# Self-attention and feed-forward overlap: per-tile stages split and reordered, with projection and gate/up filler work rotated over four PSUM banks

A Trainium2 kernel in Tile, reviewed for correctness before it was run.

## The reference

~~~python
import numpy as np
import jax
import jax.numpy as jnp
def _softmax(x, axis=-1):
    return jax.nn.softmax(x, axis=axis)
def _gelu(x):
    return jax.nn.gelu(x, approximate=True)
def _silu(x):
    return jax.nn.silu(x)
def _sigmoid(x):
    return jax.nn.sigmoid(x)
def _layernorm(x, axis=-1, eps=1e-05):
    m = jnp.mean(x, axis=axis, keepdims=True)
    v = jnp.var(x, axis=axis, keepdims=True)
    return (x - m) / jnp.sqrt(v + eps)
def _scatter_add(tgt, idx, src, axis=0):
    return tgt.at[idx].add(src)
def _segment_sum(src, seg, n):
    return jax.ops.segment_sum(src, seg, n)
kernel_name = 'mk_perceiver_d1_seqx_r4_2cb2ee'
def setup_inputs(seed: int=0):
    np.random.seed(seed)
    _w = jnp.asarray
    def _rec_inputs():
        import jax
        import jax.numpy as jnp
        _rk = jax.random.key(seed)
        x = 7.22e-05 + 1 * jax.random.normal(jax.random.fold_in(_rk, 1), (16, 64, 1024), jnp.float32)
        _lenS = 64 - jax.random.randint(jax.random.fold_in(_rk, 7), (16,), 0, max(1, 64 // 4) + 1, jnp.int32)
        _lenS2 = 1024 - jax.random.randint(jax.random.fold_in(_rk, 8), (16,), 0, max(1, 1024 // 4) + 1, jnp.int32)
        _ctx_4096P = jax.random.normal(jax.random.fold_in(_rk, 11), (16, 16, 1024), jnp.float32)
        _ctx_4096c = jax.random.dirichlet(jax.random.fold_in(_rk, 511), 0.3 * jnp.ones((16,), jnp.float32), (16, 1024))
        _ctx_4096t = jnp.einsum('bsk,bkd->bsd', _ctx_4096c, _ctx_4096P)
        _ctx_4096t = _ctx_4096t * jax.lax.rsqrt(jnp.mean(jnp.square(_ctx_4096t)) + 1e-12) * 0.953939
        ctx_4096 = 4.13588e-05 + 0.999923 * (_ctx_4096t + 0.3 * jax.random.normal(jax.random.fold_in(_rk, 611), (16, 1024, 1024), jnp.float32))
        return (x, ctx_4096)
    x, ctx_4096 = _rec_inputs()
    def _L0_xattn_setup():
        import jax, jax.numpy as jnp
        import numpy as np
        DIM = 1024
        NUM_HEADS = 32
        NUM_KV_HEADS = 8
        HEAD_DIM = DIM // NUM_HEADS
        KV_DIM = DIM // (NUM_HEADS // NUM_KV_HEADS)
        B, S = (1, 512)
        key = jax.random.key(seed)
        ks = jax.random.split(key, 7)
        w_scale = DIM ** (-0.5)
        return {'query': jax.random.normal(ks[0], (B, S, DIM), jnp.float32), 'key': jax.random.normal(ks[1], (B, S, DIM), jnp.float32), 'value': jax.random.normal(ks[2], (B, S, DIM), jnp.float32), 'Wq': jax.random.normal(ks[3], (DIM, DIM), jnp.float32) * w_scale, 'Wk': jax.random.normal(ks[4], (DIM, KV_DIM), jnp.float32) * w_scale, 'Wv': jax.random.normal(ks[5], (DIM, KV_DIM), jnp.float32) * w_scale, 'Wo': jax.random.normal(ks[6], (DIM, DIM), jnp.float32) * w_scale}
    _L0_xattn_all = _L0_xattn_setup()
    _L0_xattn_in = {k: v for k, v in _L0_xattn_all.items() if k in ('Wq', 'Wk', 'Wv', 'Wo')}
    del _L0_xattn_all
    def _L0_attn_setup():
        import jax, jax.numpy as jnp
        import numpy as np
        EMBED = 1024
        H = 32
        KV = 8
        D = EMBED // H
        REP = H // KV
        def _rope(t, cos, sin):
            t = t.reshape(*t.shape[:-1], 2, D // 2)
            t1, t2 = (t[..., 0, :], t[..., 1, :])
            return jnp.concatenate([t1 * cos - t2 * sin, t1 * sin + t2 * cos], axis=-1)
        key = jax.random.key(seed)
        ks = jax.random.split(key, 7)
        B, S = (1, 512)
        x = jax.random.normal(ks[0], (B, S, EMBED), dtype=jnp.float32)
        wq = jax.random.normal(ks[1], (EMBED, EMBED), dtype=jnp.float32) * 0.02
        bq = jax.random.normal(ks[2], (EMBED,), dtype=jnp.float32) * 0.02
        wk = jax.random.normal(ks[3], (EMBED, KV * D), dtype=jnp.float32) * 0.02
        bk = jax.random.normal(ks[4], (KV * D,), dtype=jnp.float32) * 0.02
        wv = jax.random.normal(ks[5], (EMBED, KV * D), dtype=jnp.float32) * 0.02
        bv = jax.random.normal(ks[6], (KV * D,), dtype=jnp.float32) * 0.02
        return {'x': x, 'wq': wq, 'bq': bq, 'wk': wk, 'bk': bk, 'wv': wv, 'bv': bv}
    _L0_attn_all = _L0_attn_setup()
    _L0_attn_in = {k: v for k, v in _L0_attn_all.items() if k in ('wq', 'bq', 'wk', 'bk', 'wv', 'bv')}
    del _L0_attn_all
    def _L0_ffn_setup():
        import jax, jax.numpy as jnp
        import numpy as np
        import math
        SQRT7 = math.sqrt(7.0)
        EPS = 1e-05
        def int4_quant(x):
            beta = jnp.mean(jnp.abs(x), axis=-1, keepdims=True)
            x_q = jnp.clip(jnp.round(x * SQRT7 / (beta + EPS)), -8, 7)
            return x_q * (beta * SQRT7) / SQRT7
        def int8_quant(x):
            gamma = jnp.max(jnp.abs(x), axis=-1, keepdims=True)
            x_q = jnp.clip(jnp.round(x * 127.0 / (gamma + EPS)), -128, 127)
            return x_q * gamma / 127.0
        def bitlinear(x, w, scale):
            w_mean = jnp.mean(jnp.abs(w))
            w_q = jnp.clip(jnp.round(w / (w_mean + EPS)), -1.0, 1.0)
            w_eff = w_q * w_mean * scale
            return jnp.einsum('...i,oi->...o', x, w_eff)
        key = jax.random.key(seed)
        ks = jax.random.split(key, 4)
        H, I = (1024, 2752)
        B, S = (2, 512)
        x = jax.random.normal(ks[0], (B, S, H), dtype=jnp.float32)
        w_gate = jax.random.uniform(ks[1], (I, H), jnp.float32, -1.0, 1.0) / np.sqrt(H)
        w_up = jax.random.uniform(ks[2], (I, H), jnp.float32, -1.0, 1.0) / np.sqrt(H)
        w_down = jax.random.uniform(ks[3], (H, I), jnp.float32, -1.0, 1.0) / np.sqrt(I)
        ones = jnp.ones((1,), jnp.float32)
        return {'x': x, 'w_gate': w_gate, 'w_up': w_up, 'w_down': w_down, 's_gate': ones, 's_up': ones, 's_down': ones}
    _L0_ffn_all = _L0_ffn_setup()
    _L0_ffn_in = {k: v for k, v in _L0_ffn_all.items() if k in ('w_gate', 'w_up', 'w_down', 's_gate', 's_up', 's_down')}
    del _L0_ffn_all
    return {'x': x, 'ctx_4096': ctx_4096, 'L0_xattn_Wq': _L0_xattn_in['Wq'], 'L0_xattn_Wk': _L0_xattn_in['Wk'], 'L0_xattn_Wv': _L0_xattn_in['Wv'], 'L0_xattn_Wo': _L0_xattn_in['Wo'], 'L0_attn_wq': _L0_attn_in['wq'], 'L0_attn_bq': _L0_attn_in['bq'], 'L0_attn_wk': _L0_attn_in['wk'], 'L0_attn_bk': _L0_attn_in['bk'], 'L0_attn_wv': _L0_attn_in['wv'], 'L0_attn_bv': _L0_attn_in['bv'], 'L0_ffn_w_gate': _L0_ffn_in['w_gate'], 'L0_ffn_w_up': _L0_ffn_in['w_up'], 'L0_ffn_w_down': _L0_ffn_in['w_down'], 'L0_ffn_s_gate': _L0_ffn_in['s_gate'], 'L0_ffn_s_up': _L0_ffn_in['s_up'], 'L0_ffn_s_down': _L0_ffn_in['s_down']}
def reference(x, ctx_4096, L0_xattn_Wq, L0_xattn_Wk, L0_xattn_Wv, L0_xattn_Wo, L0_attn_wq, L0_attn_bq, L0_attn_wk, L0_attn_bk, L0_attn_wv, L0_attn_bv, L0_ffn_w_gate, L0_ffn_w_up, L0_ffn_w_down, L0_ffn_s_gate, L0_ffn_s_up, L0_ffn_s_down):
    import jax
    import jax.numpy as jnp
    def _L0_xattn_ref(query, key, value, Wq, Wk, Wv, Wo):
        import jax, jax.numpy as jnp
        import numpy as np
        DIM = 1024
        NUM_HEADS = 32
        NUM_KV_HEADS = 8
        HEAD_DIM = DIM // NUM_HEADS
        KV_DIM = DIM // (NUM_HEADS // NUM_KV_HEADS)
        B, S = (1, 512)
        b, sq, _ = query.shape
        _, sk, _ = key.shape
        rep = NUM_HEADS // NUM_KV_HEADS
        q = (query @ Wq).reshape(b, sq, NUM_HEADS, HEAD_DIM).transpose(0, 2, 1, 3)
        k = (key @ Wk).reshape(b, sk, NUM_KV_HEADS, HEAD_DIM).transpose(0, 2, 1, 3)
        v = (value @ Wv).reshape(b, sk, NUM_KV_HEADS, HEAD_DIM).transpose(0, 2, 1, 3)
        k = jnp.repeat(k, rep, axis=1)
        v = jnp.repeat(v, rep, axis=1)
        scale = HEAD_DIM ** (-0.5)
        scores = jnp.einsum('bhqd,bhkd->bhqk', q, k) * scale
        probs = jax.nn.softmax(scores, axis=-1)
        out = jnp.einsum('bhqk,bhkd->bhqd', probs, v)
        out = out.transpose(0, 2, 1, 3).reshape(b, sq, DIM)
        return out @ Wo
    def _L0_attn_ref(x, wq, bq, wk, bk, wv, bv):
        import jax, jax.numpy as jnp
        import numpy as np
        EMBED = 1024
        H = 32
        KV = 8
        D = EMBED // H
        REP = H // KV
        def _rope(t, cos, sin):
            t = t.reshape(*t.shape[:-1], 2, D // 2)
            t1, t2 = (t[..., 0, :], t[..., 1, :])
            return jnp.concatenate([t1 * cos - t2 * sin, t1 * sin + t2 * cos], axis=-1)
        B, S, E = x.shape
        xq = (x @ wq + bq).reshape(B, S, H, D)
        xk = (x @ wk + bk).reshape(B, S, KV, D)
        xv = (x @ wv + bv).reshape(B, S, KV, D)
        inv_freq = 1.0 / 10000.0 ** (jnp.arange(0, D, 2, dtype=jnp.float32) / D)
        ang = jnp.arange(S, dtype=jnp.float32)[:, None] * inv_freq[None, :]
        cos, sin = (jnp.cos(ang)[:, None, :], jnp.sin(ang)[:, None, :])
        q = _rope(xq, cos, sin)
        k = _rope(xk, cos, sin)
        k = jnp.repeat(k, REP, axis=2)
        v = jnp.repeat(xv, REP, axis=2)
        scores = jnp.einsum('bqhd,bkhd->bhqk', q, k) / jnp.sqrt(jnp.float32(D))
        probs = jax.nn.softmax(scores.astype(jnp.float32), axis=-1)
        out = jnp.einsum('bhqk,bkhd->bqhd', probs, v).reshape(B, S, E)
        return out
    def _L0_ffn_ref(x, w_gate, w_up, w_down, s_gate, s_up, s_down):
        import jax, jax.numpy as jnp
        import numpy as np
        import math
        SQRT7 = math.sqrt(7.0)
        EPS = 1e-05
        def int4_quant(x):
            beta = jnp.mean(jnp.abs(x), axis=-1, keepdims=True)
            x_q = jnp.clip(jnp.round(x * SQRT7 / (beta + EPS)), -8, 7)
            return x_q * (beta * SQRT7) / SQRT7
        def int8_quant(x):
            gamma = jnp.max(jnp.abs(x), axis=-1, keepdims=True)
            x_q = jnp.clip(jnp.round(x * 127.0 / (gamma + EPS)), -128, 127)
            return x_q * gamma / 127.0
        def bitlinear(x, w, scale):
            w_mean = jnp.mean(jnp.abs(w))
            w_q = jnp.clip(jnp.round(w / (w_mean + EPS)), -1.0, 1.0)
            w_eff = w_q * w_mean * scale
            return jnp.einsum('...i,oi->...o', x, w_eff)
        xq = int4_quant(x)
        gate = bitlinear(xq, w_gate, s_gate)
        up = bitlinear(xq, w_up, s_up)
        gate = jnp.square(jax.nn.relu(gate))
        inter = int8_quant(up * gate)
        return bitlinear(inter, w_down, s_down)
    x = x + _L0_xattn_ref(_layernorm(x, axis=-1), ctx_4096, ctx_4096, L0_xattn_Wq, L0_xattn_Wk, L0_xattn_Wv, L0_xattn_Wo)
    x = x + _L0_attn_ref(_layernorm(x, axis=-1), L0_attn_wq, L0_attn_bq, L0_attn_wk, L0_attn_bk, L0_attn_wv, L0_attn_bv)
    x = x + _L0_ffn_ref(_layernorm(x, axis=-1), L0_ffn_w_gate, L0_ffn_w_up, L0_ffn_w_down, L0_ffn_s_gate, L0_ffn_s_up, L0_ffn_s_down)
    return x
_drawn_inputs = setup_inputs
def setup_inputs(seed=0):
    import zlib
    import numpy as np
    out = dict(_drawn_inputs(seed))
    spreads = {}
    factors = {'L0_attn_bq': 3.548, 'L0_attn_bk': 4.228}
    for name, (base, spread) in spreads.items():
        noise = np.random.default_rng([zlib.crc32(name.encode()), seed]).standard_normal(out[name].shape)
        drawn = base * np.exp(spread * noise) if base else spread * noise
        out[name] = jnp.asarray(drawn.astype(out[name].dtype))
    for name, factor in factors.items():
        out[name] = (out[name] * factor).astype(out[name].dtype)
    return out
~~~

## The kernel before

This version passed the check below.

Parts that the change does not touch are left out, as marked.

~~~python
import math
from contextlib import ExitStack
import numpy as np
import concourse.bass as bass
import concourse.tile as tile
from concourse import bass_isa, mybir
from concourse.masks import make_identity
from concourse._compat import with_exitstack
F32 = mybir.dt.float32
BF = mybir.dt.bfloat16
F8 = mybir.dt.float8e4
AF = mybir.ActivationFunctionType
ALU = mybir.AluOpType
AX = mybir.AxisListType
PSUM = bass.MemoryType.PSUM
DRAM = bass.MemoryType.DRAM
P = 128
DIM = 1024
B = 16
NQ = 64
NK = 1024
NT = B * NQ // P
KC = DIM // P
HD = 32
KVD = 256
INTER = 2752
NCH = 8
CW = INTER // NCH
NIC = (INTER + P - 1) // P
LAST = INTER - (NIC - 1) * P
NW = INTER * DIM
EPS = 1e-5
SCALE = HD ** -0.5
SQRT7 = math.sqrt(7.0)
MAGIC = 12582912.0
ARENA = 201.125
# ... lines 37 to 49 left out
    bv: bass.AP,
    wg: bass.AP,
    wu: bass.AP,
    wd: bass.AP,
    sg: bass.AP,
    su: bass.AP,
    sd: bass.AP,
    rope: bass.AP,
    out: bass.AP,
):
    nc = tc.nc
    const = ctx.enter_context(tc.tile_pool(name="const", bufs=1))
    small = ctx.enter_context(tc.tile_pool(name="small", bufs=6))
    arenap = ctx.enter_context(tc.tile_pool(name="arena", bufs=1))
    ps_t = ctx.enter_context(tc.tile_pool(name="ps_t", bufs=1, space=PSUM))
    ps_m = ctx.enter_context(tc.tile_pool(name="ps_m", bufs=1, space=PSUM))
    ps_w_closed = ExitStack()
    ps_w = ps_w_closed.enter_context(tc.tile_pool(name="ps_w", bufs=1, space=PSUM))
    turns = {"t": 0, "m": 0}
    def t_tile(shape, dtype, name, n=None):
        turns["t"] ^= 1
        n = turns["t"] if n is None else n
        return ps_t.tile(shape, dtype, tag=f"t{n}", name=name)
    def m_tile(name):
        turns["m"] ^= 1
        return ps_m.tile([P, 512], F32, tag=f"m{turns['m']}", name=name)
    def bank(n, name):
        if n == 2:
            return t_tile([P, 512], F32, name, 1)
        return ps_m.tile([P, 512], F32, tag=f"m{n}", name=name)
    arena = arenap.tile([P, int(ARENA * 256)], F32, name="arena")
    def place(kb, shape, dtype=F32):
        first, n = round(kb * 256), math.prod(shape) * mybir.dt.size(dtype)
        a = arena[:, first : first + (n + 3) // 4]
        if dtype != F32:
            a = a.bitcast(dtype)
        a = a[:, : math.prod(shape)]
        if len(shape) > 1:
            names = [f"a{i}" for i in range(len(shape))]
            sizes = dict(zip(names[1:], shape[1:]))
            a = a.rearrange(f"p ({' '.join(names)}) -> p {' '.join(names)}", **sizes)
        return a
    class Ring:
        def __init__(self, *kbs):
            self.kbs, self.n = kbs, 0
# ... lines 95 to 98 left out
    ident = const.tile([P, P], F32, name="ident")
    make_identity(nc, ident)
    ident_b = const.tile([P, P], BF, name="ident_b")
    neg_half = const.tile([P, 1], F32, name="neg_half")
    nc.gpsimd.memset(neg_half, -0.5)
    ones = const.tile([P, HD], F32, name="ones")
    nc.vector.memset(ones, 1.0)
    pick = const.tile([P, 2, HD], F32, name="pick")
# ... lines 107 to 109 left out
    minus = const.tile([P, P], BF, name="minus")
    nc.vector.memset(minus, -1.0)
    bq_sb = const.tile([P, 8], F32, name="bq_sb")
    bk_sb = const.tile([P, 2], F32, name="bk_sb")
    asum = const.tile([P, 3, 2 * NCH], F32, name="asum")
    tot = const.tile([P, 3], F32, name="tot")
    wmean = const.tile([P, 3], F32, name="wmean")
    inverse = const.tile([P, 3], F32, name="inverse")
    magic = const.tile([P, 2], F32, name="magic")
    for i, c in enumerate((MAGIC, -MAGIC)):
        nc.vector.memset(magic[:, i : i + 1], c)
    wscale = const.tile([P, 3], F32, name="wscale")
    beta = const.tile([P, NT], F32, name="beta")
    cgate = const.tile([P, NT], F32, name="cgate")
    cup = const.tile([P, NT], F32, name="cup")
    dram = ctx.enter_context(tc.tile_pool(name="dram", bufs=1, space=DRAM))
    ternary = [
        [dram.tile([P, INTER], F8, name=f"ternary{m}_{c}") for c in range(NCH)] for m in range(2)
    ]
    ternary_d = dram.tile([NCH, P, INTER], F8, name="ternary2")
    ternary.append([ternary_d[c] for c in range(NCH)])
    spilled = [dram.tile([P, DIM], F32, name=f"spilled{t}") for t in range(NT)]
    results = [dram.tile([P, DIM], F32, name=f"results{t}") for t in range(NT - 2)]
    tops2 = [dram.tile([2, 2048], F32, name=f"tops2_{i}") for i in range(2)]
    tops = [dram.tile([1, 1024], F32, name=f"tops{i}") for i in range(2)]
    def layernorm(dst, src, name):
        made = []
        return [
            lambda: made.append(layernorm_scale(src, name)),
            lambda: nc.vector.tensor_scalar(
                dst, src, made[0][0][:, 0:1], made[0][1], ALU.subtract, ALU.mult
            ),
        ]
    def layernorm_scale(src, name):
        stats = small.tile([P, 2, 6], F32, tag="stats", name=f"st_{name}")
        for i in range(2):
            nc.vector.bn_stats(stats[:, i, :], src[:, bass.ts(i, 512)])
        mv = small.tile([P, 2], F32, tag="mv", name=f"mv_{name}")
        nc.vector.bn_aggr(mv, stats.rearrange("p a b -> p (a b)"))
        ve = small.tile([P, 1], F32, tag="ve", name=f"ve_{name}")
        nc.vector.tensor_scalar_add(ve, mv[:, 1:2], EPS)
        rstd = small.tile([P, 1], F32, tag="rstd", name=f"rs_{name}")
        nc.gpsimd.tensor_tensor(rstd, ve, neg_half, ALU.pow)
        return mv, rstd
    early = [place(16 * half, [4, 2, 2, 4, NQ]) for half in range(2)]
    two_tiles = [place(4 * i, [2, 2, 4 * NQ]) for i in range(2)]
    two_outputs = [place(4 * i, [2, 4, 2, NQ]) for i in range(2)]
    outputs = [place(8 + 4 * t if t < 6 else 4 * (t - 6), [2, 4, P]) for t in range(NT)]
    qa = [place(16 * g, [B * 4 * NQ]) for g in range(2)]
    queries = [a.rearrange("p (b r q) -> p b r q", r=4, q=NQ) for a in qa]
# ... lines 160 to 177 left out
    def load(src):
        st = stream.next([KC, 512])
        nc.sync.dma_start(st, src)
        return st
    def load_queries(st, src, engine, pieces):
        n = 4 // pieces
        for i in range(pieces):
            engine.dma_start(st[:, i * n : (i + 1) * n], src[:, i * n : (i + 1) * n])
        return st
    def matmul_steps(out, lhsT, rhs, done, pieces=2):
        made = []
        def piece(i):
            if i == 0:
                made.append(out())
            for k in range(i * KC // pieces, (i + 1) * KC // pieces):
                nc.tensor.matmul(
                    made[0], lhsT=lhsT(k), rhs=rhs(k), start=(k == 0), stop=(k == KC - 1)
# ... lines 195 to 229 left out
    def transpose1(t):
        cols = bass.ts(t % 4, P)
        dst = [a[:, :, cols] for a in n1T[t // 4]]
        transposed(dst, n1s[t], f"n1p_{t}", tt_tile, ("act", "act"))
    def query(half, g, r, xT):
        dst = early[half][:, :, g, :, r, :]
        return matmul_steps(
# ... lines 237 to 291 left out
    def project_fast(b):
# ... lines 293 to 303 left out
        def product(name, n, weights, what, done, first=True):
            def piece(i):
                if i == 0 and first:
                    held[n] = bank(n, f"{name}_{b}")
# ... lines 308 to 319 left out
        def values(h, kts, n):
            def piece(i):
                if i == 0:
                    held[n] = bank(n, f"v_{b}_{h}_{kts[0]}")
# ... lines 324 to 338 left out
        def copy(out):
            return lambda ps: nc.scalar.copy(out, ps)
        def after_z7(ps):
            nc.vector.tensor_tensor(k21, ps, k12, ALU.subtract)
            nc.gpsimd.tensor_tensor(k22, k21, k22, ALU.subtract)
# ... lines 344 to 364 left out
    def project_first(kT, v):
        keys = [m_tile(f"k_first_{g}") for g in range(2)]
        vs = [ps_w.tile([P, 2, 2, 256], F32, tag=f"w{h}", name=f"v_first_{h}") for h in range(2)]
# ... lines 368 to 389 left out
    HALF = INTER // 2
# ... lines 391 to 428 left out
    def in_parts(to, m):
        rest = small.tile([P, 32], F32, tag="rest")
# ... lines 431 to 435 left out
    class Unit:
# ... lines 437 to 439 left out
        def by_key(self, i):
            ws = [
                ps_w.tile([P, 2, 2, 256], F32, tag=f"w{h}", name=f"t_{self.n}_{i}_{h}")
# ... lines 443 to 456 left out
            for turn in range(2):
# ... lines 458 to 461 left out
                if i == 0:
                    nc.vector.tensor_reduce(m, w.rearrange("p j a c -> p j c a"), AX.X, ALU.max)
                else:
                    for a in range(2):
                        nc.vector.tensor_tensor(m, w[:, :, a], m, ALU.max)
        def reduce(self):
            nc.vector.transpose(blocks, most)
            top = small.tile([P, HD], F32, tag="top", name=f"top_{self.n}")
            nc.vector.tensor_reduce(
                top, blocks.rearrange("p (b k) -> p b k", k=HD), AX.X, ALU.max
            )
            for i in range(4):
                nc.vector.transpose(quarters[0:HD, i, :], top[bass.ts(i, HD), :])
            nc.vector.tensor_reduce(
                turned_top[0:HD], quarters[0:HD].rearrange("p i q -> p q i"), AX.X, ALU.max
            )
        def spread(self):
            row = tops[self.n % 2]
            nc.sync.dma_start(row.rearrange("o (n c) -> (o n) c", n=HD), turned_top[0:HD])
            nc.sync.dma_start(shift_by, tops[self.n % 2].to_broadcast([P, 1024]))
        def exponentials(self, i):
            pt = self.pts[i]
            by = shift_by.rearrange("p (j c) -> p j c", j=4)[:, :, None, :]
            nc.vector.tensor_tensor(pt, pt, by.to_broadcast([P, 4, 2, 256]), ALU.subtract)
            nc.scalar.activation(pt, pt, AF.Exp)
        def sums(self, i):
            pt = self.pts[i]
            if i == 0:
                nc.gpsimd.tensor_tensor(acc, pt[:, :, 0], pt[:, :, 1], ALU.add)
            else:
                for a in range(2):
                    nc.gpsimd.tensor_tensor(acc, acc, pt[:, :, a], ALU.add)
        def values(self, waves):
            if waves[0] == 0:
                self.po = t_tile([P, 512], F32, f"o_{self.n}", 0)
            for i in waves:
                for a in range(2):
                    kt = i * 2 + a
                    for jj in range(4):
# ... lines 501 to 506 left out
                        )
        def finish(self):
            for jj in range(4):
                nc.tensor.matmul(
# ... lines 511 to 516 left out
        def quotients(self):
# ... lines 518 to 520 left out
            if self.b % 2 == 0:
                nc.vector.tensor_tensor(aside[self.g], self.po[:, 0:256], rs, ALU.mult)
            else:
                nc.vector.tensor_tensor(
                    view[:, :, 1, :], split(self.po[:, 0:256]), split(rs), ALU.mult
# ... lines 526 to 528 left out
    def project_out(t, h):
        cols = bass.ts(h, 512)
        return matmul_steps(
            lambda: m_tile(f"wo_{t}_{h}"),
            lambda k: outputs[t][:, k // 4, k % 4, :],
            lambda k: wos[h][:, k, :],
            lambda ps: nc.vector.tensor_tensor(xs[t][:, cols], ps, xs[t][:, cols], ALU.add),
            pieces=4,
        )
    n2T = [[place(kb, [4, 512]) for kb in kbs] for kbs in ((136, 144), (48, 56))]
# ... lines 539 to 543 left out
    sS = place(156, [4, 2, NQ])
    shift2, blocks2 = place(158, [2048]), place(158, [2048])
    quarters2 = place(198, [4, 2, HD])
    turned2 = place(199, [4, HD])
# ... lines 548 to 555 left out
    def norm2(t):
        n2s[t] = n2_ring.next([DIM])
        for step in layernorm(n2s[t], xs[t], f"n2_{t}"):
            step()
    def transpose2(t, tile):
        half, tl = t // 4, t % 4
        cols = bass.ts(tl, P)
        transposed([a[:, :, cols] for a in n2T[half]], n2s[t], f"n2p_{t}", tile, ("act", "dve"))
    def rotary(dst, ps, bias):
        split = lambda a: a.rearrange("p (b q) -> p b q", q=NQ)
        cos, sin = (
            rope_sb[:, None, i * NQ : (i + 1) * NQ].to_broadcast([P, 8, NQ]) for i in range(2)
        )
        biased, turned = biased_ring.next([512]), turned_ring.next([512])
        nc.scalar.activation(biased, ps, AF.Identity, bias=bias)
        nc.vector.stream_shuffle(turned, biased, swap)
        nc.vector.tensor_tensor(split(turned), split(turned), sin, ALU.mult)
        nc.gpsimd.tensor_tensor(split(biased), split(biased), cos, ALU.mult)
        nc.gpsimd.tensor_tensor(dst, split(biased), split(turned), ALU.add)
    def project2(half):
        bs = slice(half * 8, half * 8 + 8)
        def chunk(name, dst, w, col, bias):
            return matmul_steps(
                lambda: m_tile(f"{name}_{half}"),
                lambda k: w(k, col),
                lambda k: n2T[half][k // 4][:, k % 4, :],
                lambda ps: rotary(dst, ps, bias),
            )
        def values(tl):
            ps = m_tile(f"v2_{half}_{tl}")
            for k in range(KC):
                nc.tensor.matmul(
                    ps[:, :KVD],
                    lhsT=n2T[half][k // 4][:, k % 4, bass.ts(tl, P)],
                    rhs=wkvs2[:, k, KVD:],
                    start=(k == 0),
                    stop=(k == KC - 1),
                )
            nc.vector.tensor_tensor(v2[:, half * 4 + tl, :], ps[:, :KVD], bv_sb, ALU.add)
        steps = []
        kv_weight = lambda k, g: wkvs2[:, k, bass.ts(g, P)]
        for g in range(2):
            steps += chunk(f"k2_{g}", kT2[:, g, bs, :], kv_weight, g, bk_sb[:, g : g + 1])
        steps += [lambda tl=tl: values(tl) for tl in range(4)]
        for g in range(2):
            for r in range(4):
                n = g * 4 + r
                steps += chunk(
# ... lines 604 to 610 left out
    class Tile2:
        def __init__(self, t, w):
            self.t, self.w = t, w
        def by_key(self):
            t = self.t
            s = self.w.rearrange("p j (g c) -> p j g c", g=2)
            for g in range(2):
                for b2 in range(2):
                    for jj in range(4):
                        rows = bass.ts(jj, HD)
                        b = 2 * t + b2
                        nc.tensor.matmul(
                            s[bass.ts(b2, NQ), jj, g, :],
                            lhsT=kT2[rows, g, b, :],
                            rhs=qa[g][rows, bass.ts(b, 256)],
                            start=True,
                            stop=True,
                        )
            self.p = p2_ring.next([4, 2, 256])
            flat = self.p.rearrange("p j g c -> p (j g c)")
            top = small.tile([P, 2 * HD], F32, tag="top2", name=f"top2_{t}")
            for i in range(2):
                cols = bass.ts(i, 1024)
                nc.scalar.copy(
                    flat[:, cols], self.w[:, 2 * i : 2 * i + 2].rearrange("p j c -> p (j c)")
                )
                nc.vector.transpose(blocks2[:, cols], flat[:, cols])
                nc.vector.tensor_reduce(
                    top[:, bass.ts(i, HD)],
                    blocks2[:, cols].rearrange("p (b k) -> p b k", k=HD),
                    AX.X,
                    ALU.max,
                )
            for q in range(4):
                for i in range(2):
                    nc.vector.transpose(
                        quarters2[0:HD, q // 2 * 2 + i, q % 2, :],
                        top[bass.ts(q, HD), bass.ts(i, HD)],
                    )
            nc.vector.tensor_reduce(
                turned2[0:HD], quarters2[0:HD].rearrange("p n q c -> p n c q"), AX.X, ALU.max
            )
            rows = tops2[t % 2]
            nc.sync.dma_start(
                rows.rearrange("b (i p c) -> p (b i) c", i=2, c=HD), turned2[0:HD]
            )
            for b2 in range(2):
                nc.sync.dma_start(
                    shift2[bass.ts(b2, NQ)], rows[b2 : b2 + 1].to_broadcast([NQ, 2048])
                )
        def exponentials(self):
            flat = self.p.rearrange("p j g c -> p (j g c)")
            nc.vector.tensor_tensor(flat, flat, shift2, ALU.subtract)
            nc.scalar.activation(flat, flat, AF.Exp, scale=SCALE)
        def values(self):
            t, p, w = self.t, self.p, self.w
            for g in range(2):
                for jj in range(4):
                    for b2 in range(2):
                        rows = bass.ts(b2, NQ)
                        nc.tensor.matmul(
                            w[bass.ts(jj, HD), b2, bass.ts(g, 256)],
                            lhsT=v2[rows, t, bass.ts(g * 4 + jj, HD)],
                            rhs=p[rows, jj, g, :],
                            start=True,
                            stop=True,
                        )
            for g in range(2):
                for jj in range(4):
                    for b2 in range(2):
                        rows = bass.ts(b2, NQ)
                        nc.tensor.matmul(
                            w[bass.ts(jj, HD), 2 + b2, 0:256],
                            lhsT=pick[rows, g, :],
                            rhs=p[rows, jj, g, :],
                            start=(g == 0),
                            stop=(g == 1),
# ... lines 688 to 696 left out
        def finish(self):
            t, w = self.t, self.w
            flat = lambda a: a.rearrange("p b q -> p (b q)")
            for r in range(4):
                nc.tensor.transpose(w[:, 2, bass.ts(r, P)], flat(sS[:, r]), ident)
            for g in range(2):
                for r in range(4):
                    nc.tensor.transpose(w[:, g, bass.ts(r, P)], flat(oS[:, g, r]), ident)
            rt = small.tile([P, 4, 4, 2], F32, tag="rt", name=f"rt_{t}")
            nc.vector.reciprocal(
# ... lines 707 to 723 left out
        place(kb, [INTER]) for kb in (48, 58.75, 69.5, 80.25, 0, 10.75, 136, 146.75)
    ]
    wb_ring = Ring(32, 34.6875, 37.375, 40.0625, 91.25, 42.75)
    relu_ring = Ring(45.4375, 192.25)
    prod_ring = Ring(172.5, 174)
    wds = [place(112 + c if c < 16 else 6 + c, [DIM], F8) for c in range(NIC)]
    q_ring = Ring(157.5, 162.875)
    qT_ring = Ring(48, 59)
    xq3 = {}
    wbs = {}
    def quantize(t):
        xn = place(xn3_at, [DIM])
        statistics, normalize = layernorm(xn, xs[t], f"n3_{t}")
        b = beta[:, t : t + 1]
        rb = small.tile([P, 1], F32, tag="rb", name=f"rb_{t}")
        def magnitude():
            normalize()
            nc.vector.tensor_reduce(b, xn, AX.X, ALU.add, apply_absolute_value=True)
        def rounded():
            nc.vector.tensor_scalar_mul(b, b, 1.0 / DIM)
            nc.vector.tensor_scalar_add(rb, b, EPS)
            nc.vector.reciprocal(rb, rb)
            nc.vector.tensor_scalar(xn, xn, SQRT7, rb, ALU.mult, ALU.mult)
            nc.vector.tensor_scalar(xn, xn, -8.0, 7.0, ALU.max, ALU.min)
            xq3[t] = place(xq_at, [DIM], BF)
            nc.vector.tensor_scalar(xq3[t], xn, MAGIC, MAGIC, ALU.add, ALU.subtract)
            nc.gpsimd.tensor_tensor(cgate[:, t : t + 1], b, wscale[:, 0:1], ALU.mult)
            nc.gpsimd.tensor_tensor(cup[:, t : t + 1], b, wscale[:, 1:2], ALU.mult)
        return [statistics, magnitude, rounded]
    def transpose3(t):
        tp = t_tile([P, KC, P], BF, f"xqp_{t}")
        for k in range(KC):
            nc.tensor.transpose(tp[:, k, :], xq3[t][:, bass.ts(k, P)], ident_b)
        nc.scalar.copy(xqT[t], tp)
    def fetch(n):
        wbs[n] = []
        for i in range(2):
            q = wb_ring.next([KC, CW], F8)
            nc.sync.dma_start(q.rearrange("p k o -> p (k o)"), ternary[i][n % NCH])
            wbs[n].append(q)
    def gate_up(n, t, banks):
        c = n % NCH
        relu, prod = relu_ring.next([CW]), prod_ring.next([CW])
        for i in range(2):
            ps = banks(i)
            for k in range(KC):
                nc.tensor.matmul(
                    ps[:, :CW],
                    lhsT=xqT[t][:, k, :],
                    rhs=wbs[n][i][:, k, :],
# ... lines 774 to 776 left out
            if i == 0:
                nc.scalar.activation(relu, ps[:, :CW], AF.Relu, scale=cgate[:, t : t + 1])
        nc.vector.scalar_tensor_tensor(
            prod, ps[:, :CW], cup[:, t : t + 1], relu, ALU.mult, ALU.mult
        )
        nc.gpsimd.tensor_tensor(inter[t][:, bass.ts(c, CW)], prod, relu, ALU.mult)
    cos_down, q8, qTs = {}, {}, {}
    def quantize8(t):
        gamma = small.tile([P, 1], F32, tag="gamma", name=f"gamma_{t}")
        rg = small.tile([P, 1], F32, tag="rg", name=f"rg_{t}")
        def magnitude():
            nc.vector.tensor_reduce(gamma, inter[t], AX.X, ALU.max, apply_absolute_value=True)
            nc.vector.tensor_scalar_add(rg, gamma, EPS)
            nc.vector.reciprocal(rg, rg)
        def scale():
            nc.vector.tensor_scalar(inter[t], inter[t], 127.0, rg, ALU.mult, ALU.mult)
        def rounded():
            q8[t] = q_ring.next([INTER], BF)
            nc.vector.tensor_scalar(q8[t], inter[t], MAGIC, MAGIC, ALU.add, ALU.subtract)
            co = small.tile([P, 1], F32, tag="co", name=f"co_{t}")
            nc.vector.tensor_scalar(co, gamma, 1.0 / 127.0, wscale[:, 2:3], ALU.mult, ALU.mult)
            cos_down[t] = co
        return [magnitude, scale, rounded]
    def fetch_down():
        wd_rows = ternary_d.rearrange("c p f -> (c p f)").rearrange("(i h) -> i h", h=DIM)
        nc.gpsimd.memset(wds[NIC - 1][LAST:], 0.0)
        for c0, c1 in ((0, 16), (16, NIC - 1)):
            nc.sync.dma_start(
                place(112 if c0 == 0 else 22, [c1 - c0, DIM], F8),
                wd_rows[c0 * P : c1 * P].rearrange("(c p) h -> p c h", p=P),
            )
        nc.sync.dma_start(wds[NIC - 1][:LAST], wd_rows[(NIC - 1) * P :])
    def transpose8(t):
        def piece(c0):
            if c0 == 0:
                qTs[t] = qT_ring.next([NIC, P], BF)
                nc.gpsimd.memset(qTs[t][LAST:, NIC - 1, :], 0.0)
            q, qT = q8[t], qTs[t]
            n = min(8, NIC - c0)
            tp = t_tile([P, 8, P], BF, f"qp_{t}_{c0}")
            full = n if c0 + n < NIC else n - 1
            for c in range(full):
                nc.tensor.transpose(tp[:, c, :], q[:, bass.ts(c0 + c, P)], ident_b)
# ... lines 820 to 822 left out
            if full < n:
                nc.scalar.copy(qT[:LAST, NIC - 1, :], tp[:LAST, full, :])
        return [lambda c0=c0: piece(c0) for c0 in range(0, NIC, 8)]
    def down(t, h, inside=None):
        cols = bass.ts(h, 512)
        ps = m_tile(f"d_{t}_{h}")
        for c in range(NIC):
            nc.tensor.matmul(
                ps,
                lhsT=qTs[t][:, c, :],
                rhs=wds[c][:, cols],
                start=(c == 0),
                stop=(c == NIC - 1),
# ... lines 836 to 838 left out
        nc.vector.scalar_tensor_tensor(
            xs[t][:, cols], ps, cos_down[t], xs[t][:, cols], ALU.mult, ALU.add
        )
        nc.sync.dma_start(out[bass.ts(t, P), cols], xs[t][:, cols])
    fillers = []
    def fill(n=1):
        for _ in range(n):
            if fillers:
                fillers.pop(0)()
    with tc.manual_schedule():
        kT, v, key_steps, value_steps = project(0)
# ... lines 850 to 858 left out
        for t in range(NT // 2):
            key_steps[1][t]()
            transpose1(t)
        unit, last = Unit(0, kT, v), None
        for half in range(2):
            for g in range(2):
                for r in range(4):
                    for step in query(half, g, r, n1T[half]):
                        step()
                    if half == 0 and g == 1:
                        transpose1(4 + r)
                    if half == 1 and r % 2 == 0:
                        unit.by_key(2 * g + r // 2)
                    treat_piece()
                    if half == 1 and g == 1 and r == 2:
# ... lines 874 to 882 left out
        for n in range(2 * B):
            b = n // 2
            if n % 2 == 0:
# ... lines 886 to 897 left out
                else:
                    for t in range(4):
                        load_x(xs[t], t)
                    for h in range(2):
                        for t in (4, 5):
                            fillers += project_out(t, h)
                    for t in (0, 1):
                        for h in range(2):
                            fillers += project_out(t, h)
            following = Unit(n + 1, *tiles[(n + 1) // 2]) if n + 1 < 2 * B else None
            for i in range(4):
                if following:
                    following.by_key(i)
                    if i == 3:
                        following.reduce()
# ... lines 913 to 920 left out
                fast, odd = 1 <= b < B - 1, n % 2
                if not odd and fast:
                    if i == 2:
                        load_context(b + 1, 1)
# ... lines 925 to 938 left out
                if n == 2 * B - 3 and i == 2:
                    for t in (4, 5, 0, 1, 2, 3):
                        nc.sync.dma_start(outputs[t].rearrange("p g r c -> p (g r c)"), results[t])
                fill(2)
                if i == 0 and not odd and fast:
                    add_to_chain(b + 1, 0, 0)
                if i < 3 and (n < 8 or i % 2 == 0 and (n, i) != (8, 0) or odd and i == 1):
                    treat_piece()
                held_back = not odd and fast
                if i in (1, 2) and following:
                    unit.exponentials(2 * i - 2)
                    if i == 1 or not held_back:
                        unit.sums(2 * i - 2)
                if i == 1 and not odd and fast:
                    add_to_pair(b + 1)
                if i == 1 and not following:
                    unit.exponentials(1)
                    unit.sums(1)
                fill(1 if i == 0 and fast else 2)
                if n < 8 and i == 0:
                    treat_piece()
# ... lines 960 to 963 left out
                if i == 1 and odd and b + 2 < B:
                    add_to_chain(b + 2, 1, 1)
                if last and i == 0:
                    last.values((2, 3))
                    last.finish()
                if i == 0 and not following:
                    unit.exponentials(0)
                    unit.sums(0)
                if i in (1, 2) and following:
                    unit.exponentials(2 * i - 1)
                    if i == 2 or not held_back:
                        unit.sums(2 * i - 1)
                while later:
                    later.pop(0)()
                if last and i == 1:
                    last.quotients()
                if i == 1 and not following:
                    for e in (2, 3):
                        unit.exponentials(e)
                        unit.sums(e)
                if i == 2:
                    unit.values((0, 1))
                if i == 3 and not following:
                    unit.values((2, 3))
            if n == 2 * B - 4:
# ... lines 989 to 992 left out
            if n == 2 * B - 2:
                for t in (6, 7):
                    load_x(xs[t], t)
            last, unit = unit, following
        fill(len(fillers))
        for t in (2, 3):
            for h in range(2):
                fillers += project_out(t, h)
                if t == 2:
                    fillers += [lambda h=h: norm2(h)]
            fillers += [lambda t=t: (transpose2(t - 2, m_tile), norm2(t))]
        fill(9)
        last.finish()
        last.quotients()
        fill(len(fillers))
        for h in range(2):
            fillers += project_out(6, h)
        fillers += [lambda: transpose2(2, m_tile)]
        for h in range(2):
            fillers += project_out(7, h)
        fill(len(fillers))
        transpose2(3, m_tile)
        nc.sync.dma_start(rope_sb, rope)
        nc.sync.dma_start(bv_sb, bv.to_broadcast([P, KVD]))
        for g in range(2):
            wqs2.append(load_queries(stream.next([4, KC, P]), wq2[g], nc.sync, 1))
        for n, step in enumerate(project2(0)):
            step()
            if n % 2 == 1 and n < 8:
                norm2(4 + n // 2)
            if n % 2 == 1 and 2 < n < 10:
                transpose2(4 + n // 2 - 1, tt_tile)
        fillers += project2(1)
        ps_w_closed.close()
        ps_w2 = ps_w_closed.enter_context(tc.tile_pool(name="ps_w2", bufs=1, space=PSUM))
        w = ps_w2.tile([P, 4, 512], F32, name="w2")
        fill(2)
        two, last = None, None
        for t in range(NT + 1):
            two, last = (Tile2(t, w) if t < NT else None), two
            late = t >= NT // 2
            if t == NT // 2 - 2:
                for n in range(2):
                    fetch(n)
            if t == NT // 2:
                fill(len(fillers))
                fetch(2)
                steps = [(n, tt) for n in range(NCH) for tt in range(NT // 2)]
                steps[:12] = [s for s in steps[:12] if s[1] < 3] + [(n, 3) for n in range(3)]
                def beside(n, tt):
                    gate_up(n, tt, lambda i: m_tile(f"gu_{n}_{tt}_{i}"))
                    if tt == NT // 2 - 1:
                        fetch(n + 3)
                fillers += [lambda s=s: beside(*s) for s in steps]
            if last:
                last.exponentials()
            if two:
                two.by_key()
            fill()
            if t > 1:
                transpose3(t - 2)
            fill()
            pieces = []
            if last:
                last.values()
                fill()
                last.finish()
                pieces = quantize(t - 1) if t < NT else []
            else:
                fill()
            fill(2 if late else 1)
            for piece in pieces:
                piece()
                fill()
        fill(len(fillers))
        pieces = quantize(NT - 1)
        pieces[0]()
        steps = [(n, t) for n in range(NCH, 2 * NCH) for t in range(NT // 2, NT)]
        steps[:12] = [s for s in steps[:12] if s[1] < NT - 1] + [s for s in steps[:12] if s[1] == NT - 1]
        beside = {9 + 2 * i: step for i, step in enumerate(sum(map(quantize8, range(4)), []))}
        beside[0] = lambda: (pieces[1](), fetch_down())
        beside[2] = pieces[2]
        beside[6] = lambda: transpose3(NT - 1)
        for t in range(2):
            for i, step in enumerate(transpose8(t)):
                beside[14 + 8 * t + 2 * i] = step
            beside[20 + 8 * t] = lambda t=t: (down(t, 0), down(t, 1))
        more = None
        for i, (n, t) in enumerate(steps):
            if i == 2:
                ps_w_closed.close()
                more = ctx.enter_context(tc.tile_pool(name="ps_g", bufs=4, space=PSUM))
            if more:
                gate_up(n, t, lambda j: more.tile([P, 512], F32, tag="g", name=f"g_{n}_{t}_{j}"))
            else:
                gate_up(n, t, lambda j: m_tile(f"gu_{n}_{t}_{j}"))
            if i in beside:
                beside[i]()
            if t == NT - 1 and n + 3 < 2 * NCH:
                fetch(n + 3)
        for step in transpose8(2):
            step()
        for t in range(2, NT):
            if t + 2 < NT:
                for step in quantize8(t + 2):
                    step()
            down(t, 0)
            following = transpose8(t + 1) if t + 1 < NT else []
            for step in following[:2]:
                step()
            down(t, 1, following[2] if following else None)
def _rope_constants():
    inv = np.float32(1.0) / np.float32(10000.0) ** (
        np.arange(0, HD, 2, dtype=np.float32) / np.float32(HD)
    )
    ang = np.arange(NQ, dtype=np.float32)[:, None] * inv.astype(np.float32)[None, :]
    rows = np.arange(P) % (HD // 2)
    sign = np.where(np.arange(P) % HD < HD // 2, -1.0, 1.0).astype(np.float32)
    cos, sin = np.cos(ang).astype(np.float32), np.sin(ang).astype(np.float32)
    return np.concatenate([cos.T[rows], sin.T[rows] * sign[:, None]], axis=1)
def _query_weights(w):
    return w.reshape(KC, P, 2, 4, 4, HD).transpose(2, 1, 4, 0, 3, 5).reshape(2, P, 4, KC, P)
# ... lines 1115 to 1118 left out
def kernel(**inputs):
# ... lines 1120 to 1146 left out
    args = [
        nc.dram_tensor(k, v.shape, mybir.dt.from_np(v.dtype), kind="ExternalInput").ap()
        for k, v in arrays.items()
    ]
    args.append(nc.dram_tensor("out_0", (B * NQ, DIM), F32, kind="ExternalOutput").ap())
# ... lines 1152 to 1156 left out
~~~

## The change

The second-attention loop interleaves three strands: scores of tile `t`, values and output of tile `t - 1`, and filler matmuls. This version starts each trip with the next tile's score matmuls. It splits the softmax maximum, row spread, subtraction and exponential into separate stages, and also splits one quantize step, so that VectorE, ScalarE and TensorE wait less on each other. Filler work (`project2(1)` and the gate/up products) rotates over four PSUM banks through `four_tile` instead of two. Two gate/up steps are issued as soon as they are queued, to cover the start of the second half.

~~~diff
--- before.py
+++ after.py
@@ -64,16 +64,21 @@
     ps_t = ctx.enter_context(tc.tile_pool(name="ps_t", bufs=1, space=PSUM))
     ps_m = ctx.enter_context(tc.tile_pool(name="ps_m", bufs=1, space=PSUM))
     ps_w_closed = ExitStack()
     ps_w = ps_w_closed.enter_context(tc.tile_pool(name="ps_w", bufs=1, space=PSUM))
-    turns = {"t": 0, "m": 0}
+    turns = {"t": 0, "m": 0, "four": 0}
     def t_tile(shape, dtype, name, n=None):
         turns["t"] ^= 1
         n = turns["t"] if n is None else n
         return ps_t.tile(shape, dtype, tag=f"t{n}", name=name)
     def m_tile(name):
         turns["m"] ^= 1
         return ps_m.tile([P, 512], F32, tag=f"m{turns['m']}", name=name)
+    def four_tile(name):
+        turns["four"] = (turns["four"] + 1) % 4
+        if turns["four"] < 2:
+            return ps_m.tile([P, 512], F32, tag=f"m{turns['four']}", name=name)
+        return t_tile([P, 512], F32, name, turns["four"] - 2)
     def bank(n, name):
         if n == 2:
             return t_tile([P, 512], F32, name, 1)
         return ps_m.tile([P, 512], F32, tag=f"m{n}", name=name)
@@ -571,19 +576,19 @@
         nc.vector.stream_shuffle(turned, biased, swap)
         nc.vector.tensor_tensor(split(turned), split(turned), sin, ALU.mult)
         nc.gpsimd.tensor_tensor(split(biased), split(biased), cos, ALU.mult)
         nc.gpsimd.tensor_tensor(dst, split(biased), split(turned), ALU.add)
-    def project2(half):
+    def project2(half, tile):
         bs = slice(half * 8, half * 8 + 8)
         def chunk(name, dst, w, col, bias):
             return matmul_steps(
-                lambda: m_tile(f"{name}_{half}"),
+                lambda: tile(f"{name}_{half}"),
                 lambda k: w(k, col),
                 lambda k: n2T[half][k // 4][:, k % 4, :],
                 lambda ps: rotary(dst, ps, bias),
             )
         def values(tl):
-            ps = m_tile(f"v2_{half}_{tl}")
+            ps = tile(f"v2_{half}_{tl}")
             for k in range(KC):
                 nc.tensor.matmul(
                     ps[:, :KVD],
                     lhsT=n2T[half][k // 4][:, k % 4, bass.ts(tl, P)],
@@ -626,43 +631,46 @@
                             start=True,
                             stop=True,
                         )
             self.p = p2_ring.next([4, 2, 256])
-            flat = self.p.rearrange("p j g c -> p (j g c)")
-            top = small.tile([P, 2 * HD], F32, tag="top2", name=f"top2_{t}")
+            self.flat = self.p.rearrange("p j g c -> p (j g c)")
             for i in range(2):
-                cols = bass.ts(i, 1024)
                 nc.scalar.copy(
-                    flat[:, cols], self.w[:, 2 * i : 2 * i + 2].rearrange("p j c -> p (j c)")
-                )
-                nc.vector.transpose(blocks2[:, cols], flat[:, cols])
-                nc.vector.tensor_reduce(
-                    top[:, bass.ts(i, HD)],
-                    blocks2[:, cols].rearrange("p (b k) -> p b k", k=HD),
-                    AX.X,
-                    ALU.max,
-                )
+                    self.flat[:, bass.ts(i, 1024)],
+                    self.w[:, 2 * i : 2 * i + 2].rearrange("p j c -> p (j c)"),
+                )
+            self.top = small.tile([P, 2 * HD], F32, tag="top2", name=f"top2_{t}")
+        def maxima(self, i):
+            cols = bass.ts(i, 1024)
+            nc.vector.transpose(blocks2[:, cols], self.flat[:, cols])
+            nc.vector.tensor_reduce(
+                self.top[:, bass.ts(i, HD)],
+                blocks2[:, cols].rearrange("p (b k) -> p b k", k=HD),
+                AX.X,
+                ALU.max,
+            )
+        def row(self):
             for q in range(4):
                 for i in range(2):
                     nc.vector.transpose(
                         quarters2[0:HD, q // 2 * 2 + i, q % 2, :],
-                        top[bass.ts(q, HD), bass.ts(i, HD)],
+                        self.top[bass.ts(q, HD), bass.ts(i, HD)],
                     )
             nc.vector.tensor_reduce(
                 turned2[0:HD], quarters2[0:HD].rearrange("p n q c -> p n c q"), AX.X, ALU.max
             )
-            rows = tops2[t % 2]
+            rows = tops2[self.t % 2]
             nc.sync.dma_start(
                 rows.rearrange("b (i p c) -> p (b i) c", i=2, c=HD), turned2[0:HD]
             )
             for b2 in range(2):
                 nc.sync.dma_start(
                     shift2[bass.ts(b2, NQ)], rows[b2 : b2 + 1].to_broadcast([NQ, 2048])
                 )
+        def subtract(self):
+            nc.vector.tensor_tensor(self.flat, self.flat, shift2, ALU.subtract)
         def exponentials(self):
-            flat = self.p.rearrange("p j g c -> p (j g c)")
-            nc.vector.tensor_tensor(flat, flat, shift2, ALU.subtract)
-            nc.scalar.activation(flat, flat, AF.Exp, scale=SCALE)
+            nc.scalar.activation(self.flat, self.flat, AF.Exp, scale=SCALE)
         def values(self):
             t, p, w = self.t, self.p, self.w
             for g in range(2):
                 for jj in range(4):
@@ -738,19 +746,20 @@
         rb = small.tile([P, 1], F32, tag="rb", name=f"rb_{t}")
         def magnitude():
             normalize()
             nc.vector.tensor_reduce(b, xn, AX.X, ALU.add, apply_absolute_value=True)
-        def rounded():
+        def scaled():
             nc.vector.tensor_scalar_mul(b, b, 1.0 / DIM)
             nc.vector.tensor_scalar_add(rb, b, EPS)
             nc.vector.reciprocal(rb, rb)
             nc.vector.tensor_scalar(xn, xn, SQRT7, rb, ALU.mult, ALU.mult)
+        def rounded():
             nc.vector.tensor_scalar(xn, xn, -8.0, 7.0, ALU.max, ALU.min)
             xq3[t] = place(xq_at, [DIM], BF)
             nc.vector.tensor_scalar(xq3[t], xn, MAGIC, MAGIC, ALU.add, ALU.subtract)
             nc.gpsimd.tensor_tensor(cgate[:, t : t + 1], b, wscale[:, 0:1], ALU.mult)
             nc.gpsimd.tensor_tensor(cup[:, t : t + 1], b, wscale[:, 1:2], ALU.mult)
-        return [statistics, magnitude, rounded]
+        return [statistics, magnitude, scaled, rounded]
     def transpose3(t):
         tp = t_tile([P, KC, P], BF, f"xqp_{t}")
         for k in range(KC):
             nc.tensor.transpose(tp[:, k, :], xq3[t][:, bass.ts(k, P)], ident_b)
@@ -1015,15 +1024,15 @@
         nc.sync.dma_start(rope_sb, rope)
         nc.sync.dma_start(bv_sb, bv.to_broadcast([P, KVD]))
         for g in range(2):
             wqs2.append(load_queries(stream.next([4, KC, P]), wq2[g], nc.sync, 1))
-        for n, step in enumerate(project2(0)):
+        for n, step in enumerate(project2(0, m_tile)):
             step()
             if n % 2 == 1 and n < 8:
                 norm2(4 + n // 2)
             if n % 2 == 1 and 2 < n < 10:
                 transpose2(4 + n // 2 - 1, tt_tile)
-        fillers += project2(1)
+        fillers += project2(1, four_tile)
         ps_w_closed.close()
         ps_w2 = ps_w_closed.enter_context(tc.tile_pool(name="ps_w2", bufs=1, space=PSUM))
         w = ps_w2.tile([P, 4, 512], F32, name="w2")
         fill(2)
@@ -1039,35 +1048,49 @@
                 fetch(2)
                 steps = [(n, tt) for n in range(NCH) for tt in range(NT // 2)]
                 steps[:12] = [s for s in steps[:12] if s[1] < 3] + [(n, 3) for n in range(3)]
                 def beside(n, tt):
-                    gate_up(n, tt, lambda i: m_tile(f"gu_{n}_{tt}_{i}"))
+                    gate_up(n, tt, lambda i: four_tile(f"gu_{n}_{tt}_{i}"))
                     if tt == NT // 2 - 1:
                         fetch(n + 3)
                 fillers += [lambda s=s: beside(*s) for s in steps]
+                fill(2)
+            pieces = quantize(t - 1) if last and two else []
+            def piece():
+                if pieces:
+                    pieces.pop(0)()
+            if two:
+                two.by_key()
+            if last:
+                last.subtract()
+            fill()
             if last:
                 last.exponentials()
             if two:
-                two.by_key()
+                two.maxima(0)
             fill()
             if t > 1:
                 transpose3(t - 2)
-            fill()
-            pieces = []
             if last:
                 last.values()
+            if two:
+                two.maxima(1)
+            fill()
+            if last:
+                last.finish()
+            if two:
+                two.row()
+            for n in range(4):
+                if n == 3 and not late and two:
+                    break
                 fill()
-                last.finish()
-                pieces = quantize(t - 1) if t < NT else []
-            else:
-                fill()
-            fill(2 if late else 1)
-            for piece in pieces:
                 piece()
-                fill()
+            while pieces:
+                piece()
         fill(len(fillers))
         pieces = quantize(NT - 1)
         pieces[0]()
+        pieces[2:] = [lambda two=pieces[2:]: [piece() for piece in two]]
         steps = [(n, t) for n in range(NCH, 2 * NCH) for t in range(NT // 2, NT)]
         steps[:12] = [s for s in steps[:12] if s[1] < NT - 1] + [s for s in steps[:12] if s[1] == NT - 1]
         beside = {9 + 2 * i: step for i, step in enumerate(sum(map(quantize8, range(4)), []))}
         beside[0] = lambda: (pieces[1](), fetch_down())
~~~

## The check

The check is the build for the chip, then a run in the instruction-level simulator with its race detector on. The run must end, and the outputs must be finite and agree with the reference within bounds. The ways it can end:

A. it passes
B. a data race: two accesses to the same memory (SBUF, PSUM or DRAM) that nothing orders, a PSUM bank conflict among them
C. a semaphore race: a wait that different increments can meet, or an increment or clear that is not ordered with a wait and can change what the wait sees
D. deadlock or hang: instructions wait on each other for ever, whether the build finds the cycle, the simulator stops, or the run times out
E. NaN or inf turns up in an output or on the way
F. wrong values: finite, but they differ from the reference by more than the check allows
G. a read of memory that was never written or still holds another tile's data, or an access out of bounds
H. the build refuses the kernel: no space, an operand or instruction that the hardware rules do not allow, or a check of the builder such as low-precision accumulation
I. the chip stops the program with an error

## The review, before the run

**Filler order against `transpose3` (least trusted).** `gate_up(n, t)` reads `lhsT=xqT[t][:, k, :]`. The only writer shown is `nc.scalar.copy(xqT[t], tp)` in `transpose3(t)`, issued for tiles 0 to 6 in trip `t + 2`. The only thing that puts writer before reader is issue order, so the pops must be counted.

The queue built at `t == NT // 2` (trip 4) starts (0,0), (0,1), (0,2), (1,0), (1,1), (1,2), (2,0), (2,1), (2,2), (0,3), (1,3), (2,3). `fill(len(fillers))` has just emptied it, so these are the first pops.

- **Before, trip 4:** one pop (0,0), then `transpose3(2)`, then seven more, eight in all. Trip 5 pops the ninth, (2,2), then runs `transpose3(3)`, then pops (0,3). This fits exactly, with no slack.
- **After, trip 4:** the new `fill(2)` takes (0,0) and (0,1). `xqT[0]` and `xqT[1]` exist from trips 2 and 3. The `fill()` after `last.subtract()` takes (0,2). The `fill()` after `two.maxima(0)` takes (1,0). Only then does `transpose3(2)` run. So (0,2) multiplies an `xqT[2]` that has not been produced.
- **After, trip 5:** trip 4 pops 2+1+1+1+4 = 9. The two pops ahead of `transpose3(3)` are therefore (0,3) and (1,3), and both read an unwritten `xqT[3]`.

Tile does not repair this. It sees a read followed by a write and makes the later copy wait. Nothing repeats the products, so `inter[2]` chunk 0 and `inter[3]` chunks 0 and 1 stay wrong.

**What the early read returns.** `xqT` is used as bf16; its definition is left out, but it is presumably a view of the single `arena` tile. In that case no stale-tile refusal is expected, and the ordered accesses leave the race detector nothing to report. The arena is packed and reused, so the bytes are probably old fp32 weights or activations. Read as bf16, every other element is the low half of an fp32, with an almost random exponent. About 1 in 256 of those is Inf or NaN. Half the tokens contract 1024 such elements, so about 98% of those rows meet one. NaN then passes through `prod`, `inter`, `q8` and `down` to the output. If the bytes were ternary F8 or other tame data, the result would be finite but wrong. If they were never written, the outcome would be G instead.

**`blocks2` and `shift2` share address 158.** `last.subtract()` reads `shift2` before `two.maxima(0)` writes `blocks2`. `two.row()` refills `shift2` after both maxima. Safe.

**`w` (four banks).** `by_key` writes it and the two copies empty it into `self.p`. `last.values()`, `last.finish()` and the next `by_key` follow in program order. Safe.

**`p2_ring`.** Two tiles are live at once, as before.

**`four_tile` slots.** A `project2` chunk stays open across two fills, so a `transpose3` between them on the same t tag would deadlock. Steps run 0–1 before the loop, then six per trip. Trip 2 runs 14 and 15 before `transpose3(0)`, and trip 3 runs 20 and 21 before `transpose3(1)`. Both pairs are whole chunks, so no t bank is open. `gate_up` opens and empties its banks within one step. All 24 steps end in trip 3.

**PSUM size.** A `[P, 512]` F32 tile is 2 KiB, one bank, and `bank` already used a t tag that way.

**`quantize`.** `pieces` drains within the trip, `xn` was already live across fills, and the tail regroups into three pieces for `beside`. Safe.

**Weight ring.** Step order is unchanged, so `fetch(n + 3)` still follows the last reader of chunk `n`.

**Numerics.** The softmax and quantize arithmetic itself is unchanged.

Chances: A 3%, B 1%, C 1%, D 3%, E 64%, F 18%, G 8%, H 1%, I 1%.
Forecast: E.

## The result

The version produced NaN or inf.

~~~text
NonfiniteError: the PE array's copy of I-8010's weights has 38 nan elements, 0.23193359375%
~~~

## The repair

A later version passed the same check. Against the failing version:

~~~diff
--- before.py
+++ after.py
@@ -1047,35 +1047,36 @@
                 fill(len(fillers))
                 fetch(2)
                 steps = [(n, tt) for n in range(NCH) for tt in range(NT // 2)]
                 steps[:12] = [s for s in steps[:12] if s[1] < 3] + [(n, 3) for n in range(3)]
                 def beside(n, tt):
                     gate_up(n, tt, lambda i: four_tile(f"gu_{n}_{tt}_{i}"))
                     if tt == NT // 2 - 1:
                         fetch(n + 3)
                 fillers += [lambda s=s: beside(*s) for s in steps]
+            if t > 1:
+                transpose3(t - 2)
+            if t == NT // 2:
                 fill(2)
             pieces = quantize(t - 1) if last and two else []
             def piece():
                 if pieces:
                     pieces.pop(0)()
             if two:
                 two.by_key()
             if last:
                 last.subtract()
             fill()
             if last:
                 last.exponentials()
             if two:
                 two.maxima(0)
             fill()
-            if t > 1:
-                transpose3(t - 2)
             if last:
                 last.values()
             if two:
                 two.maxima(1)
             fill()
             if last:
                 last.finish()
             if two:
                 two.row()
~~~

## Which parts matter

Each of these was run through the same check:

- only the part of the repair at lines 1056 to 1056 (from `fill(2)`) of the failing version: passed the check
- only the part of the repair at lines 1071 to 1072 (from `if t > 1:`) of the failing version: produced NaN or inf, as before

## Why

**The fault.** The gate/up product of a token tile is issued before the transpose that makes its operand. `gate_up(n, t)` takes `lhsT=xqT[t][:, k, :]`. The writer shown for the first tiles is `nc.scalar.copy(xqT[t], tp)`, issued by `transpose3(t - 2)` in the loop. Fillers are plain calls, so a filler popped earlier reads whatever lies at that address, and the later copy is only ordered behind the read.

**The count.** `NT` is 8, so the gate/up queue is built in trip 4. It begins (0,0), (0,1), (0,2), (1,0), (1,1), (1,2), (2,0), (2,1), (2,2), (0,3), (1,3).

In trip 4 the new `fill(2)` takes (0,0) and (0,1), whose tiles were transposed in trips 2 and 3. The `fill()` after `last.subtract()` takes (0,2), and the one after `two.maxima(0)` takes (1,0). `transpose3(2)` follows only then, so (0,2) has read `xqT[2]` too early.

Five more pops make nine for the trip. In trip 5 the two pops ahead of `transpose3(3)` are (0,3) and (1,3), and both read `xqT[3]` too early.

The old loop popped one step before `transpose3(2)` and eight in trip 4. Its trip 5 popped (2,2), transposed tile 3, and only then popped (0,3). That order had no slack, and by the count the two pops of the added `fill(2)` broke it.

**The message.** 38 elements are 0.23193359375% of 16384, which is 128 × 128, the size of one `xqT[t][:, k, :]`. The message is not of a read of never-written memory, so these bytes were written by something else.

The number fits fp32 data read as bf16. Half of the elements are then low halves of fp32 words. If their bits are close to random, 1 in 256 has an all-ones exponent, and nearly all of those are NaN. That predicts about 32. The definition of `xqT` is left out, so which older arena data lay there is not shown.

**The repair.** The part at line 1056 puts `transpose3(t - 2)` ahead of `fill(2)` and of every other pop of its trip that follows the building of the queue. `xqT[2]` then exists before (0,2), and in trip 5 `xqT[3]` exists before (0,3), the tenth step, which the nine pops of trip 4 do not reach. The source is ready: `xq3[t - 2]` is completed in the trip before, because `while pieces:` drains all pieces there.

Run alone, this part passed. In that run the old call remained, so each tile that the loop transposes was transposed twice. The second transpose came before any piece of that trip could overwrite `xq3`, so it wrote the same values again.

The part at lines 1071 to 1072 deletes the old call. Run alone it gave NaN or inf as before, as expected, since the loop then transposes nothing. In the full repair it removes duplicate work and has no share in the cure.

The repair cures the order; it does not hide the symptom. The splitting of the softmax into `maxima`, `row` and `subtract`, the split of `rounded`, and `four_tile` all stay in the passing version and are not the fault.

**Not settled.** The message does not say which filler or which `k` I-8010 belongs to. By the count, (0,2) is the first step that could read foreign bytes. By the same count, dropping the new `fill(2)` alone would put (0,0) and (0,1) before `transpose3(2)`, and (2,1) and (2,2) before `transpose3(3)`, which keeps the order; that was not run.

## On a chip

Yes: the products would use old bytes as weights on a chip too, so chunk 0 of `inter[2]` and chunks 0 and 1 of `inter[3]` would be wrong, and `down`, which sums over all chunks, would carry the damage over whole rows of the output. This rests on the code's issue order; what the old bytes would be on a chip, and so whether the result is NaN or merely wrong, is not shown.

## The review in hindsight

The review was right. The deciding step was writing out the queue and counting pops against `transpose3` in both versions: "So (0,2) multiplies an `xqT[2]` that has not been produced." The count for the old loop, "This fits exactly, with no slack", showed why two added pops were enough to break it.

The choice of E over G and F came from treating `xqT` as a bf16 view of one reused arena tile, with "About 1 in 256 of those is Inf or NaN". The message's 38 in 16384 agrees with that rate applied to half of the elements. The review followed the NaN to the output, while the run stopped earlier, at the weights in the PE array; the letter is the same.

The other places that the review called safe all remain in the version that passed.

## What to carry to other kernels

When filler work is popped from a queue between fixed stages and its producers are among those stages, the pop count decides whether a consumer is issued after its producer. After any added, removed or moved pop, write out the queue and recount which item each pop takes before every producer call, in every trip. Where buffers are hand-placed in one shared arena tile, an early read may find another buffer's bytes and show up as a small share of NaN, not as a refused read. Issuing the producer ahead of all pops in its trip removes the dependence on that trip's pops, but the pops of earlier trips still count: here trip 4 takes nine, and a tenth would be (0,3), ahead of `transpose3(3)` again.
